# A change to a kernel

A Trainium2 kernel in Tile for eight cores. Each change is traced through the code before it is run; then its result is given, and at the end why.

## The inputs

From the reference program:

~~~python
kernel_name = 'mk_early_fusion_d1_tok_img768_r4_2cabc1'
~~~

The reference program's inputs, by name, type and shape, before any split over the cores:

~~~text
x: bfloat16 [8, 3, 96, 96]
txt: bfloat16 [8, 512, 192]
L0_tok_W: bfloat16 [192, 768]
L0_tok_b: bfloat16 [192]
L0_attn_Wq: bfloat16 [192, 192]
L0_attn_Wk: bfloat16 [192, 192]
L0_attn_Wv: bfloat16 [192, 192]
L0_attn_Wo: bfloat16 [192, 192]
L0_attn_gammas: bfloat16 [3]
L0_attn_gn_weight: bfloat16 [192]
L0_attn_gn_bias: bfloat16 [192]
L0_ffn_router_w: bfloat16 [16, 192]
L0_ffn_w1: bfloat16 [192, 3072]
L0_ffn_w2: bfloat16 [3072, 192]
~~~

## The kernel

This version passes the check below.

~~~python
import numpy as np
import ml_dtypes
from concourse import bass, mybir
from concourse.libnrt import get_dma_mask_from_physical, logical_to_physical_core_id, PhysicalAddress
BF = mybir.dt.bfloat16
F32 = mybir.dt.float32
AF = mybir.ActivationFunctionType
OP = mybir.AluOpType
AX = mybir.AxisListType
L = 548
NB = 5
D = 192
NW = 24
NP = 36
EPS = 1e-5
CA = 384
PS = bass.MemoryType.PSUM
def input_shard_spec():
    ax = ("core_a", "core_b", "hbm")
    return {"x": (ax, None, None, None), "txt": (ax, None, None)}
def _expert(w):
    return w if w < 8 else 8 + (w - 8) // 2
def kernel(tc, ins, outs):
    nc = tc.nc
    V, S, G, T, SP = nc.vector, nc.scalar, nc.gpsimd, nc.tensor, nc.sync
    out = outs[0]
    x = ins["x"]
    with (
        tc.tile_pool(name="const", bufs=1) as cp,
        tc.tile_pool(name="sb", bufs=3) as sb,
        tc.tile_pool(name="sbT", bufs=8) as sbT,
        tc.tile_pool(name="psS", bufs=3, space=PS) as psS,
        tc.tile_pool(name="psT", bufs=2, space=PS) as psT,
        tc.tile_pool(name="psO", bufs=1, space=PS) as psO,
        tc.tile_pool(name="psY", bufs=1, space=PS) as psY,
        tc.tile_pool(name="psX", bufs=1, space=PS) as psX,
    ):
        def bank(pool, dt=F32):
            return pool.tile([128, 512 if dt == F32 else 1024], dt, name="bank")
        ntmp = [0]
        def tmp(dt=F32):
            ntmp[0] += 1
            return bank((psO, psY)[ntmp[0] % 2], dt)
        def order(inst, prev):
            tc.add_manual_dep(inst.ins, prev.ins.name,
                              mybir.DependencyInfo(mybir.DependencyClass.NoSync, mybir.DependencyReason.DATA),
                              reason="order")
        pe_prev = [None]
        def pch(inst):
            if pe_prev[0] is not None:
                order(inst, pe_prev[0])
            pe_prev[0] = inst
            return inst
        ident = cp.tile([128, 128], BF, name="ident")
        h = cp.tile([128, NB, D], BF, name="h")
        hN = cp.tile([128, 4, D], BF, name="hN")
        wqk = cp.tile([128, 3, D], BF, name="wqk")
        wst = cp.tile([96, 2, 2, D], BF, name="wst")
        wtok = cp.tile([96, 2, 768], BF, name="wtok")
        patch = cp.tile([128, 768], BF, name="patch")
        patchT = cp.tile([128, 6, 128], BF, name="patchT")
        bb = cp.tile([NP, D], BF, name="bb")
        gam = cp.tile([128, 3], BF, name="gam")
        gnp = cp.tile([96, 2, 2], BF, name="gnp")
        rw = cp.tile([16, D], BF, name="rw")
        w1 = cp.tile([128, 2, 3072], BF, name="w1")
        w2 = cp.tile([128, NW, D], BF, name="w2")
        dist = cp.tile([128, L], F32, name="dist")
        dec = cp.tile([128, 3, L], F32, name="dec")
        sel = cp.tile([96, 2, 2, 96], BF, name="sel")
        vmask = cp.tile([128, 4, 128], BF, name="vmask")
        vone = cp.tile([128, 3 * 65], F32, name="vone")
        hd = lambda t: (96 * t + np.arange(96)) // 64
        sel_np = np.zeros((96, 2, 2, 96), np.float32)
        for t in range(2):
            for u in range(2):
                sel_np[:, t, u, :] = hd(t)[:, None] == hd(u)[None, :]
        vm_np = np.zeros((128, 4, 128), np.float32)
        for b in range(4):
            for i in range(5):
                if b < i:
                    vm_np[:, b, 36 + i] = 1.0
        vo_np = np.zeros((128, 3, 65), np.float32)
        vo_np[0:36, :, 64] = 1.0
        sel_d = nc.inline_tensor(sel_np.reshape(96, -1).astype(ml_dtypes.bfloat16), name="sel_c")
        vm_d = nc.inline_tensor(vm_np.reshape(128, -1).astype(ml_dtypes.bfloat16), name="vm_c")
        vo_d = nc.inline_tensor(vo_np.reshape(128, -1), name="vo_c")
        def wload(eng, k, name):
            eng.dma_start(out=wst[:, k, :, :], in_=ins[name][:, :].rearrange("(z p) d -> p z d", p=96))
        def xload(eng, i, c):
            eng.dma_start(out=patch[6 * i:6 * i + 6, 256 * c:256 * c + 256].rearrange("j (r q) -> j r q", r=16),
                          in_=x[0, c, 16 * i:16 * i + 16, :].rearrange("r (j q) -> j r q", q=16))
        S.preload_act_table_set("natural_log_exp_and_others")
        SP.dma_start(out=h[:, 0:4, :], in_=ins["txt"][0, :, :].rearrange("(p s) d -> p s d", s=4))
        SP.dma_start(out=wqk[:, 0, :], in_=ins["L0_attn_Wq"][0:128, :])
        SP.dma_start(out=wqk[:, 1, :], in_=ins["L0_attn_Wk"][0:128, :])
        SP.dma_start(out=wqk[0:64, 2, :], in_=ins["L0_attn_Wq"][128:192, :])
        SP.dma_start(out=wqk[64:128, 2, :], in_=ins["L0_attn_Wk"][128:192, :])
        wload(SP, 0, "L0_attn_Wv")
        S.dma_start(out=wtok[:], in_=ins["L0_tok_W"][:, :].rearrange("(z p) d -> p z d", p=96))
        G.memset(ident[:], 1.0)
        G.affine_select(out=ident[:], in_=ident[:], pattern=[[-1, 128]], compare_op=OP.is_equal,
                        fill=0.0, base=0, channel_multiplier=1)
        G.dma_start(out=gam[:], in_=ins["L0_attn_gammas"][:].partition_broadcast(128))
        G.iota(dist[:], pattern=[[1, L]], base=0, channel_multiplier=-1, allow_small_or_imprecise_dtypes=True)
        V.memset(patch[:], 0.0)
        V.memset(h[:, 4, :], 0.0)
        for n, (i, c) in enumerate([(i, c) for i in range(6) for c in range(3)]):
            xload(G if n % 5 in (1, 3) else SP, i, c)
        SP.dma_start(out=vmask[:].rearrange("p b c -> p (b c)"), in_=vm_d[:, :])
        SP.dma_start(out=bb[:], in_=ins["L0_tok_b"][:].partition_broadcast(NP))
        SP.dma_start(out=vone[:], in_=vo_d[:, :])
        wload(SP, 1, "L0_attn_Wo")
        SP.dma_start(out=hN[:, 0:2, :], in_=ins["txt"][0, 0:256, :].rearrange("(p s) d -> p s d", s=2))
        SP.dma_start(out=hN[:, 2:4, :], in_=ins["txt"][0, 256:512, :].rearrange("(s p) d -> p s d", p=128))
        SP.dma_start(out=rw[:], in_=ins["L0_ffn_router_w"][:, :])
        SP.dma_start(out=gnp[:, 0, :], in_=ins["L0_attn_gn_weight"][:].rearrange("(t p) -> p t", p=96))
        SP.dma_start(out=gnp[:, 1, :], in_=ins["L0_attn_gn_bias"][:].rearrange("(t p) -> p t", p=96))
        SP.dma_start(out=sel[:].rearrange("p a b c -> p (a b c)"), in_=sel_d[:, :])
        SP.dma_start(out=w1[:, 0, :], in_=ins["L0_ffn_w1"][0:128, :])
        SP.dma_start(out=w1[:, 1, :], in_=ins["L0_ffn_w1"][64:192, :])
        SP.dma_start(out=w2[:, 0:8, :], in_=ins["L0_ffn_w2"][0:1024, :].rearrange("(b p) d -> p b d", p=128))
        SP.dma_start(out=w2[:, 8:24, :].rearrange("p (b s) d -> p b s d", s=2),
                     in_=ins["L0_ffn_w2"][1024:3072, :].rearrange("(b p s) d -> p b s d", p=128, s=2))
        wT = cp.tile([96, 2, 576], BF, name="wT")
        woT = cp.tile([96, 2, D], BF, name="woT")
        rwT = cp.tile([128, 2, 16], BF, name="rwT")
        wtokT = cp.tile([128, 6, D], BF, name="wtokT")
        xn = cp.tile([128, NB, D], BF, name="xn")
        xnT = cp.tile([96, 2, 640], BF, name="xnT")
        qp = [cp.tile([128, 640], BF, name=f"qp{k}") for k in range(3)]
        kA = cp.tile([128, L], BF, name="kA")
        kB = cp.tile([128, L], BF, name="kB")
        va = cp.tile([128, NB, 3, 65], BF, name="va")
        wvp = cp.tile([96, 2, 3, 65], BF, name="wvp")
        lng = cp.tile([128, 3], F32, name="lng")
        epsb = cp.tile([128, 1], F32, name="epsb")
        onesm = cp.tile([128, 2], BF, name="onesm")
        oT = cp.tile([97, 2, 640], BF, name="oT")
        V.memset(epsb[:], EPS)
        V.memset(qp[0][64:128, :], 0.0)
        V.memset(qp[1][0:64, :], 0.0)
        V.memset(qp[2][0:64, :], 0.0)
        V.memset(qp[0][0:64, L:640], 0.0)
        V.memset(qp[1][64:128, L:640], 0.0)
        V.memset(qp[2][64:128, L:640], 0.0)
        V.memset(xnT[:, :, L:640], 0.0)
        G.memset(va[:, 0:4, :, 64:65], 1.0)
        G.memset(patchT[:], 0.0)
        G.memset(wvp[:, :, :, 64:65], 0.0)
        G.memset(rwT[0:64, 1, :], 0.0)
        G.memset(onesm[:], 1.0)
        G.memset(onesm[:, 1:2], 0.0)
        G.memset(onesm[0:NP, 1:2], 1.0)
        wd = [L - 128 * i for i in range(NB)]
        sd = [cp.tile([128, 3, wd[i] + 5], F32, name=f"sd{i}") for i in range(NB)]
        pw = [128 * (4 - i) + 128 for i in range(NB)]
        P = [cp.tile([128, 3, pw[i]], BF, name=f"P{i}") for i in range(NB)]
        for i in (3, 2, 1, 0, 4):
            G.memset(sd[i][:, :, wd[i]:wd[i] + 5], -1e30)
            if i:
                G.memset(sd[i][:, :, wd[i] + i:wd[i] + i + 1], 0.0)
            G.memset(P[i][:, :, wd[i] + 5:pw[i]], 0.0)
        st = cp.tile([128, NB, 6], F32, name="st")
        mv = cp.tile([128, NB, 2], F32, name="mv")
        rs = cp.tile([128, NB], F32, name="rs")
        def ln_stats(src, blocks, st, mv, rs):
            for b in blocks:
                V.bn_stats(out=st[:, b, :], in_=src(b))
                V.bn_aggr(out=mv[:, b, :], in_=st[:, b, :])
            b0, b1 = blocks[0], blocks[-1] + 1
            S.activation(out=rs[:, b0:b1], in_=mv[:, b0:b1, 1], func=AF.Ln, bias=epsb[:, 0:1])
            return S.activation(out=rs[:, b0:b1], in_=rs[:, b0:b1], func=AF.Exp, scale=-0.5)
        def ln_apply(eng, src, dst, b, mv, rs):
            return eng.tensor_scalar(out=dst[:, b, :], in0=src(b), scalar1=mv[:, b, 0:1], scalar2=rs[:, b:b + 1],
                              op0=OP.subtract, op1=OP.mult)
        hb = lambda b: h[:, b, :]
        rexp = ln_stats(hb, [0, 1, 2, 3], st, mv, rs)
        for t in range(2):
            pt = bank(psS, BF)
            for k in range(3):
                T.transpose(out=pt[0:96, 128 * k:128 * k + 128], in_=wqk[:, k, 96 * t:96 * t + 96], identity=ident[:])
            S.copy(out=wT[:, t, 0:384], in_=pt[0:96, 0:384])
        pt = tmp(BF)
        for t in range(2):
            for z in range(2):
                T.transpose(out=pt[0:96, 192 * t + 96 * z:192 * t + 96 * z + 96], in_=wst[:, 0, z, 96 * t:96 * t + 96],
                            identity=ident[0:96, 0:96])
        wvev = S.copy(out=wT[:, :, 384:576], in_=pt[0:96, 0:384].rearrange("d (t c) -> d t c", t=2))
        for b in range(4):
            lapply = ln_apply(V, hb, xn, b, mv, rs)
        for t in range(2):
            pt = bank(psT, BF)
            for b in range(4):
                xtr = T.transpose(out=pt[0:96, 128 * b:128 * b + 128], in_=xn[:, b, 96 * t:96 * t + 96], identity=ident[:])
            last_x = (V.tensor_copy if t else S.copy)(out=xnT[:, t, NP:L].rearrange("d (p s) -> d s p", s=4),
                                                      in_=pt[0:96, 0:512].rearrange("d (s p) -> d s p", s=4))
            if t == 0:
                xev = last_x
        for z in range(2):
            pt = tmp(BF)
            for k in range(3):
                for t in range(2):
                    order(T.transpose(out=pt[:, 192 * k + 96 * t:192 * k + 96 * t + 96],
                                      in_=wtok[:, t, 128 * (3 * z + k):128 * (3 * z + k) + 128],
                                      identity=ident[0:96, 0:96]), xtr)
            order(V.tensor_copy(out=wtokT[:, 3 * z:3 * z + 3, :], in_=pt[:, 0:576].rearrange("p (k d) -> p k d", k=3)), last_x)
        order(V.tensor_scalar(out=lng[:], in0=gam[:], scalar1=1e-18, scalar2=None, op0=OP.max), lapply)
        order(S.activation(out=lng[:], in_=lng[:], func=AF.Ln), wvev)
        for hh in range(3):
            order(S.activation(out=dec[:, hh, :], in_=dist[:], func=AF.Exp, scale=lng[:, hh:hh + 1]), xev)
        G.affine_select(out=dec[:, :, 0:128], in_=dec[:, :, 0:128], pattern=[[0, 3], [1, 128]], compare_op=OP.is_ge,
                        fill=0.0, base=0, channel_multiplier=-1)
        def qk(c0, c1):
            n = c1 - c0
            for g in range(3):
                pq = bank(psS) if n > 64 else tmp()
                for t in range(2):
                    T.matmul(out=pq[:, 0:n], lhsT=wT[:, t, 128 * g:128 * g + 128], rhs=xnT[:, t, c0:c1], start=t == 0, stop=t == 1)
                if g == 0:
                    V.tensor_scalar(out=qp[0][0:64, c0:c1], in0=pq[0:64, 0:n], scalar1=0.125, scalar2=None, op0=OP.mult)
                    V.tensor_scalar(out=qp[1][64:128, c0:c1], in0=pq[64:128, 0:n], scalar1=0.125, scalar2=None, op0=OP.mult)
                elif g == 1:
                    S.copy(out=kA[:, c0:c1], in_=pq[:, 0:n])
                else:
                    S.copy(out=kB[:, c0:c1], in_=pq[:, 0:n])
                    S.mul(out=qp[2][64:128, c0:c1], in_=pq[0:64, 0:n], mul=0.125)
        def vblk(b):
            pv = tmp()
            for t in range(2):
                T.matmul(out=pv[:, 0:D], lhsT=xnT[:, t, 128 * b:128 * b + 128], rhs=wT[:, t, 384:576], start=t == 0, stop=t == 1)
            (V.tensor_copy if b % 2 else S.copy)(out=va[:, b, :, 0:64], in_=pv[:, 0:D].rearrange("p (h e) -> p h e", h=3))
        qk(NP, L)
        for b in (3, 2, 1):
            vblk(b)
        for t in range(2):
            G.tensor_copy(out=wvp[:, t, :, 0:64], in_=wT[:, t, 384:576].rearrange("p (h e) -> p h e", h=3))
        G.memset(oT[96:97, 1, :], 1.0)
        px = bank(psX)
        pt = bank(psT, BF)
        for k in range(6):
            T.transpose(out=pt[:, 128 * k:128 * k + 128], in_=patch[:, 128 * k:128 * k + 128], identity=ident[:])
        V.tensor_copy(out=patchT[:, :, 0:NP], in_=pt[:, 0:768].rearrange("p (k c) -> p k c", k=6)[:, :, 0:NP])
        pe = tmp()
        for k in range(6):
            T.matmul(out=pe[:, 0:D], lhsT=patchT[:, k, :], rhs=wtokT[:, k, :], start=k == 0, stop=k == 5)
        V.tensor_tensor(out=h[0:NP, 4, :], in0=pe[0:NP, 0:D], in1=bb[:], op=OP.add)
        ln_stats(hb, [4], st, mv, rs)
        ln_apply(V, hb, xn, 4, mv, rs)
        pt = tmp(BF)
        for t in range(2):
            T.transpose(out=pt[0:96, 128 * t:128 * t + 128], in_=xn[:, 4, 96 * t:96 * t + 96], identity=ident[:])
        S.copy(out=xnT[:, :, 0:NP], in_=pt[0:96, 0:256].rearrange("d (t c) -> d t c", t=2)[:, :, 0:NP])
        vblk(0)
        pv = tmp()
        for b in range(4):
            T.matmul(out=pv[:, 0:195], lhsT=vmask[:, b, :], rhs=va[:, b, :, :].rearrange("p h e -> p (h e)"),
                     start=b == 0, stop=False)
        for t in range(2):
            T.matmul(out=pv[:, 0:195], lhsT=xnT[:, t, 512:640], rhs=wvp[:, t, :, :].rearrange("p h e -> p (h e)"),
                     start=False, stop=t == 1)
        V.tensor_tensor(out=va[:, 4, :, :].rearrange("p h e -> p (h e)"), in0=pv[:, 0:195], in1=vone[:], op=OP.add)
        qk(0, NP)
        pt = tmp(BF)
        for t in range(2):
            for z in range(2):
                T.transpose(out=pt[0:96, 192 * t + 96 * z:192 * t + 96 * z + 96],
                            in_=wst[:, 1, z, 96 * t:96 * t + 96], identity=ident[0:96, 0:96])
        S.copy(out=woT[:], in_=pt[0:96, 0:384].rearrange("d (t c) -> d t c", t=2))
        woP = cp.tile([96, 2, D], BF, name="woP")
        G.tensor_tensor(out=woP[:], in0=woT[:], in1=gnp[:, 0, :].unsqueeze(2).broadcast_to([96, 2, D]), op=OP.mult)
        pt = tmp(BF)
        for t in range(2):
            T.transpose(out=pt[:, 16 * t:16 * t + 16], in_=rw[:, 64 * t:64 * t + 128], identity=ident[0:16, 0:16])
        S.copy(out=rwT[:, 0, :], in_=pt[:, 0:16])
        S.copy(out=rwT[64:128, 1, :], in_=pt[64:128, 16:32])
        units = [(i, hh) for i in (3, 2, 1, 0, 4) for hh in range(3)]
        nms, pTs, pos = {}, {}, {}
        def stage_a(i, hh):
            w = wd[i]
            c0 = 128 * i
            if hh == 0:
                nms[i] = cp.tile([128, 4], F32, name=f"nm{i}")
            nm = nms[i]
            kk = kB if hh == 2 else kA
            parts = [(0, w)] if w <= 512 else [(0, 274), (274, w)]
            init = 0.0 if i else -3.0e38
            for z, (a0, a1) in enumerate(parts):
                sp_ = bank(psS)
                T.matmul(out=sp_[:, 0:a1 - a0], lhsT=qp[hh][:, c0:c0 + 128], rhs=kk[:, c0 + a0:c0 + a1], start=True, stop=True)
                k = hh if z == len(parts) - 1 else 3
                V.tensor_tensor_reduce(out=sd[i][:, hh, a0:a1], in0=sp_[:, 0:a1 - a0], in1=dec[:, hh, a0:a1], scale=1.0,
                                       scalar=init, op0=OP.mult, op1=OP.max, accum_out=nm[:, k:k + 1])
                init = nm[:, 3:4]
            V.tensor_scalar(out=nm[:, hh:hh + 1], in0=nm[:, hh:hh + 1], scalar1=-1.0, scalar2=None, op0=OP.mult)
            S.activation(out=P[i][:, hh, 0:w + 5], in_=sd[i][:, hh, :], func=AF.Exp, bias=nm[:, hh:hh + 1])
        def stage_b(i, hh):
            nj = NB - i
            pt = bank(psT, BF)
            for j in range(nj):
                T.transpose(out=pt[:, 128 * j:128 * j + 128], in_=P[i][:, hh, 128 * j:128 * j + 128], identity=ident[:])
            pT = sbT.tile([128, 640], BF, name="pT")
            (V.tensor_copy if hh == 1 else S.copy)(out=pT[:, 0:128 * nj], in_=pt[:, 0:128 * nj])
            pTs[i, hh] = pT
        def stage_c(i, hh):
            nj = NB - i
            if hh == 0:
                pos[i] = bank(psO)[:, 0:195].rearrange("p (h e) -> p h e", h=3)
            pov, pT = pos[i], pTs[i, hh]
            last = i == units[-1][0]
            ch = pch if last and hh == 2 else (lambda inst: inst)
            for j in range(nj):
                ch(T.matmul(out=pov[:, hh, :], lhsT=pT[:, 128 * j:128 * j + 128], rhs=va[:, i + j, hh, :], start=j == 0, stop=j == nj - 1))
            if hh < 2:
                return
            if last:
                warm(WARM[0])
            c0 = 128 * i
            rc = sb.tile([128, 3], F32, name="rc")
            V.reciprocal(out=rc[:], in_=pov[:, :, 64])
            ob = sb.tile([128, D], BF, name="ob")
            V.tensor_tensor(out=ob[:].rearrange("p (h e) -> p h e", h=3), in0=pov[:, :, 0:64],
                            in1=rc[:].unsqueeze(2).broadcast_to([128, 3, 64]), op=OP.mult)
            oq = sb.tile([128, D], BF, name="oq")
            (V if last else G).tensor_tensor(out=oq[:], in0=ob[:], in1=ob[:], op=OP.mult)
            mc = 1 if i == 4 else 0
            def sums(k, src):
                for t in range(2):
                    ch(T.matmul(out=px[0:96, 2 * t + k:2 * t + k + 1], lhsT=src[:, 96 * t:96 * t + 96], rhs=onesm[:, mc:mc + 1],
                                start=(i, k, t) == (units[0][0], 0, 0), stop=last, skip_group_check=True))
            def flip():
                ot = bank(psY, BF)[0:96, 0:256]
                for t in range(2):
                    ch(T.transpose(out=ot[:, 128 * t:128 * t + 128], in_=ob[:, 96 * t:96 * t + 96], identity=ident[:]))
                S.copy(out=oT[0:96, :, c0:c0 + 128], in_=ot.rearrange("d (t c) -> d t c", t=2))
            if last:
                sums(0, ob)
                sums(1, oq)
                flip()
            else:
                flip()
                sums(0, ob)
                sums(1, oq)
        WARM = (8, 4, 15, 24)
        wb = [None]
        def warm(n):
            if wb[0] is None:
                wb[0] = bank(psS)
            for _ in range(n):
                pch(T.matmul(out=wb[0][:, 0:128], lhsT=ident[:], rhs=ident[:], start=True, stop=True))
        LOOK = 6
        for u in units[:LOOK]:
            stage_a(*u)
        for n, u in enumerate(units):
            if n + LOOK < len(units):
                stage_a(*units[n + LOOK])
            stage_b(*u)
            if n:
                stage_c(*units[n - 1])
        stage_c(*units[-1])
        xn2 = cp.tile([128, NB, D], BF, name="xn2")
        xn2T = cp.tile([128, 2, 512], BF, name="xn2T")
        xn2P = cp.tile([128, 2, 128], BF, name="xn2P")
        h2p = cp.tile([NP, D], F32, name="h2p")
        gsum = cp.tile([96, 2, 2], BF, name="gsum")
        m2 = cp.tile([96, 2], F32, name="m2")
        ga = cp.tile([96, 2], F32, name="ga")
        gv = cp.tile([96, 2], F32, name="gv")
        gc = cp.tile([96, 2], BF, name="gc")
        woS = cp.tile([97, 2, D], BF, name="woS")
        st2 = cp.tile([128, NB, 6], F32, name="st2")
        mv2 = cp.tile([128, NB, 2], F32, name="mv2")
        rs2 = cp.tile([128, NB], F32, name="rs2")
        nmr = cp.tile([128, NB], F32, name="nmr")
        fT = cp.tile([128, 2, 128], BF, name="fT")
        G.memset(xn2[:, 4, :], 0.0)
        G.memset(fT[:], 0.0)
        G.memset(xn2P[:, :, NP:128], 0.0)
        acb = [bank(psT) for _ in range(2)]
        acc = [acb[b % 2][:, 256 * (b // 2):256 * (b // 2) + D] for b in range(4)]
        acc4 = px[:, 64:64 + D]
        for b in range(4):
            T.matmul(out=acc[b], lhsT=ident[:], rhs=hN[:, b, :], start=b < 2, stop=False, skip_group_check=True)
        RN = 1.0 / (64.0 * L)
        V.tensor_scalar(out=gsum[:].rearrange("p t k -> p (t k)"), in0=px[0:96, 0:4], scalar1=RN, scalar2=None, op0=OP.mult)
        pr = bank(psO)[:, 0:D]
        for t in range(2):
            pch(T.matmul(out=pr, lhsT=gnp[:, 1, t:t + 1].broadcast_to([96, 128]), rhs=woT[:, t, :], start=t == 0, stop=False,
                         skip_group_check=True))
        warm(WARM[1])
        pgv = px[0:96, 32:36].rearrange("p (u k) -> p u k", u=2)
        for u in range(2):
            for t in range(2):
                pch(T.matmul(out=pgv[:, u, :], lhsT=sel[:, t, u, :], rhs=gsum[:, t, :], start=t == 0, stop=t == 1))
        pch(T.matmul(out=acc4, lhsT=ident[:], rhs=h[:, 4, :], start=True, stop=False, skip_group_check=True))
        warm(WARM[2])
        S.activation(out=m2[:], in_=pgv[:, :, 0], func=AF.Square)
        for u in range(2):
            V.scalar_tensor_tensor(out=gv[:, u:u + 1], in0=pgv[:, u, 1:2], scalar=m2[:, u:u + 1], in1=m2[:, u:u + 1],
                                   op0=OP.max, op1=OP.subtract)
        S.activation(out=gv[:], in_=gv[:], func=AF.Ln, bias=epsb[0:96, 0:1])
        S.activation(out=gv[:], in_=gv[:], func=AF.Exp, scale=-0.5)
        igc = V.scalar_tensor_tensor(out=gc[:], in0=pgv[:, :, 0], scalar=-1.0, in1=gv[:], op0=OP.mult, op1=OP.mult)
        order(V.tensor_scalar(out=woS[0:96, 0, :], in0=woP[:, 0, :], scalar1=gv[:, 0:1], scalar2=None, op0=OP.mult), igc)
        S.mul(out=woS[0:96, 1, :], in_=woP[:, 1, :], mul=gv[:, 1:2])
        for t in range(2):
            pch(T.matmul(out=pr, lhsT=gc[:, t:t + 1].broadcast_to([96, 128]), rhs=woP[:, t, :], start=False, stop=t == 1,
                         skip_group_check=True))
        S.copy(out=woS[96:97, 1, :], in_=pr[96:97, :])
        for t in range(2):
            for b in range(4):
                ot = oT[0:96 + t, t, NP:L]
                ot = ot[:, 0:256].rearrange("d (p s) -> d s p", s=2)[:, b, :] if b < 2 else ot[:, 128 * b:128 * b + 128]
                pch(T.matmul(out=acc[b], lhsT=ot,
                             rhs=woS[0:96 + t, t, :], start=False, stop=t == 1, skip_group_check=True))
        for t in range(2):
            pch(T.matmul(out=acc4, lhsT=oT[0:96 + t, t, 0:128], rhs=woS[0:96 + t, t, :], start=False, stop=t == 1,
                         skip_group_check=True))
        warm(WARM[3])
        def rstd(b0, b1, n=128):
            S.activation(out=rs2[0:n, b0:b1], in_=mv2[0:n, b0:b1, 1], func=AF.Ln, bias=epsb[0:n, 0:1])
            return S.activation(out=rs2[0:n, b0:b1], in_=rs2[0:n, b0:b1], func=AF.Exp, scale=-0.5)
        rexp = []
        for p in range(2):
            for b in (2 * p, 2 * p + 1):
                order(V.bn_stats(out=st2[:, b, :], in_=acc[b]), igc)
            for b in (2 * p, 2 * p + 1):
                agg = V.bn_aggr(out=mv2[:, b, :], in_=st2[:, b, :])
            rexp.append(rstd(2 * p, 2 * p + 2))
        for p in range(2):
            b = 2 * p + 1
            i = V.scalar_tensor_tensor(out=nmr[:, b:b + 1], in0=mv2[:, b, 0:1], scalar=-1.0, in1=rs2[:, b:b + 1], op0=OP.mult, op1=OP.mult)
            order(i, agg)
            i = V.tensor_scalar(out=xn2[:, b - 1, :], in0=acc[b - 1], scalar1=mv2[:, b - 1, 0:1], scalar2=rs2[:, b - 1:b],
                                op0=OP.subtract, op1=OP.mult)
            if p == 0:
                order(V.bn_stats(out=st2[0:NP, 4, :], in_=acc4[0:NP, :]), i)
                V.bn_aggr(out=mv2[0:NP, 4, :], in_=st2[0:NP, 4, :])
            i = S.activation(out=xn2[:, b, :], in_=acc[b], func=AF.Identity, bias=nmr[:, b:b + 1], scale=rs2[:, b:b + 1])
            order(i, rexp[1])
        ex4 = rstd(4, 5, NP)
        for b in range(4):
            pt = bank(psS, BF)
            for t in range(2):
                pch(T.transpose(out=pt[:, 128 * t:128 * t + 128], in_=xn2[:, b, 64 * t:64 * t + 128], identity=ident[:]))
            xev = (S.copy if b == 2 else V.tensor_copy)(out=xn2T[:, :, 128 * b:128 * b + 128],
                                                       in_=pt[:, 0:256].rearrange("d (t c) -> d t c", t=2))
        cscrB = nc.dram_tensor("cscrB", [16, NP], BF)
        cscrA = nc.dram_tensor("cscrA", [8, 512], BF)
        combA = cp.tile([128, 16, 512], BF, name="combA")
        combB = cp.tile([128, 16, NP], BF, name="combB")
        def router(lhs, nb, early, lg, pc):
            lg = lg.rearrange("p (b e) -> p b e", b=nb)
            for k in range(nb):
                for t in range(2):
                    pch(T.matmul(out=lg[:, k, :], lhsT=lhs(t, k), rhs=rwT[:, t, :], start=early and t == 0, stop=t == 1,
                                 skip_group_check=True))
            yield
            m8 = cp.tile([128, nb, 8], F32, name=f"m8{nb}")
            th = cp.tile([128, nb, 16], F32, name=f"th{nb}")
            dn = cp.tile([128, nb, 16], F32, name=f"dn{nb}")
            mr = cp.tile([128, nb, 16], F32, name=f"mr{nb}")
            cb = cp.tile([128, 192], BF, name=f"cb{nb}")
            sm = cp.tile([128, nb], F32, name=f"sm{nb}")
            G.memset(cb[:], 0.0)
            for k in range(nb):
                V.max(out=m8[:, k, :], in_=lg[:, k, :])
            V.tensor_tensor(out=th[:], in0=lg, in1=m8[:, :, 0:1].broadcast_to([128, nb, 16]), op=OP.subtract)
            if early:
                ex = S.activation(out=th[:], in_=th[:], func=AF.Exp)
                order(gtab(), ex)
            else:
                ex = S.activation(out=th[:], in_=th[:], func=AF.Tanh, scale=0.5)
                order(ex, gtab())
            for k in range(nb):
                V.match_replace(out=mr[:, k, :], in_to_replace=m8[:, k, :], in_values=lg[:, k, :], imm_value=-3.0e38)
            V.tensor_tensor(out=mr[:], in0=mr[:], in1=lg, op=OP.is_lt)
            if not early:
                V.tensor_scalar(out=dn[:], in0=th[:], scalar1=-1.0, scalar2=1.0, op0=OP.mult, op1=OP.add)
                V.reciprocal(out=dn[:], in_=dn[:])
                V.scalar_tensor_tensor(out=mr[:], in0=th[:], scalar=1.0, in1=mr[:], op0=OP.add, op1=OP.mult)
                th = dn
            for k in range(nb):
                V.tensor_tensor_reduce(out=mr[:, k, :], in0=mr[:, k, :], in1=th[:, k, :], scale=1.0, scalar=0.0,
                                       op0=OP.mult, op1=OP.add, accum_out=sm[:, k:k + 1])
            V.reciprocal(out=sm[:], in_=sm[:])
            icb = V.tensor_tensor(out=cb[:, 0:16 * nb].rearrange("p (b e) -> p b e", b=nb), in0=mr[:],
                            in1=sm[:].unsqueeze(2).broadcast_to([128, nb, 16]), op=OP.mult)
            yield ex
            if early:
                pc = bank(psO, BF)
                for k in range(nb):
                    pch(T.transpose(out=pc[:, 128 * k:128 * k + 128], in_=cb[:, 16 * k:16 * k + 128], identity=ident[:]))
                n = 128 * nb
            else:
                n = NP
                pch(T.matmul(out=pc, lhsT=cb[:, 0:128], rhs=ident[:, 0:n], start=False, stop=True, skip_group_check=True))
            cT = cp.tile([16, n], BF, name=f"cT{nb}")
            yield cT, V.tensor_copy(out=cT[:], in_=pc[0:16, 0:n])
        gt = []
        def gtab():
            if not gt:
                gt.append(S.preload_act_table_set("gelu_apprx_tanh_and_others"))
                order(gt[0], ex4)
            return gt[0]
        lgb = bank(psO)
        rA = router(lambda t, k: xn2T[:, t, 128 * k:128 * k + 128], 4, True,
                    lgb[:, 0:64], None)
        next(rA)
        lnp = V.tensor_scalar(out=xn2[0:NP, 4, :], in0=acc4[0:NP, :], scalar1=mv2[0:NP, 4, 0:1], scalar2=rs2[0:NP, 4:5],
                              op0=OP.subtract, op1=OP.mult)
        osb = cp.tile([128, NB, D], BF, name="osb")
        hT = [cp.tile([128, 512], BF, name=f"hT{w}") for w in range(NW)]
        hP = [cp.tile([128, 12, NP], BF, name=f"hP{k}") for k in range(2)]
        seq6 = [{'S': psS, 'Y': psY, 'X': psX, 'O': psO}[c] for c in 'SSSYXSSOSYXSSOSYXSSOSYXS']
        nph = [0]
        def w1c(w, t):
            if w < 8:
                return lambda r0, r1: w1[r0:r1, t, 128 * w:128 * w + 128]
            e, s = (w - 8) // 2, (w - 8) % 2
            return lambda r0, r1: w1[r0:r1, t, 1024 + 256 * e:1280 + 256 * e].rearrange("p (q s) -> p q s", s=2)[:, :, s]
        def wide(w, out, rhs, start):
            t = w % 2
            pch(T.matmul(out=out, lhsT=w1c(w, t)(0, 128), rhs=rhs[:, t, :], start=start, stop=False, skip_group_check=True))
        def half(w, out, rhs):
            t = 1 - w % 2
            r0 = 64 * t
            pch(T.matmul(out=out, lhsT=w1c(w, t)(r0, r0 + 64), rhs=rhs[r0:r0 + 64, t, :], start=False, stop=True,
                         skip_group_check=True))
        def up(g, banks, after=None):
            ws = range(4 * g, 4 * g + 4)
            ph = {}
            for w in ws:
                ph[w] = bank(banks[nph[0] % len(banks)])
                nph[0] += 1
                wide(w, ph[w][:], xn2T, True)
            for w in ws:
                half(w, ph[w][:], xn2T)
            for w in ws:
                gi = S.activation(out=hT[w][:], in_=ph[w][:], func=AF.Gelu_apprx_tanh)
                order(gi, gtab())
                if after is not None:
                    order(gi, after)
        def gate(g, after=None):
            for w in range(4 * g, 4 * g + 4):
                i = (G if w % 4 == 2 and w < 20 else V).tensor_tensor(out=hT[w][:], in0=hT[w][:], in1=combA[:, _expert(w), :], op=OP.mult)
                if after is not None:
                    order(i, after)
        def down(ws, blocks):
            for w in ws:
                for b in blocks:
                    pch(T.matmul(out=acc[b], lhsT=hT[w][:, 128 * b:128 * b + 128], rhs=w2[:, w, :],
                                 start=False, stop=w == NW - 1, skip_group_check=True))
        up(0, seq6)
        next(rA)
        cTA, _ = next(rA)
        order(lnp, _)
        order(V.tensor_copy(out=h2p[:], in_=acc4[0:NP, :]), lnp)
        SP.dma_start(out=cscrA[:, :], in_=cTA[8:16, :])
        for e in range(10):
            if e % 5 < 4:
                k = e - e // 5
                SP.dma_start(out=combA[:, k, :], in_=cTA[k:k + 1, :].unsqueeze(1).broadcast_to([1, 128, 512]))
            else:
                k = 8 + 4 * (e // 5)
                SP.dma_start(out=combA[:, k:k + 4, :].rearrange("p e c -> p (e c)"),
                             in_=cscrA[k - 8:k - 4, :].rearrange("r c -> (r c)").partition_broadcast(128))
        gate(0)
        up(1, seq6)
        gate(1)
        ptp = acb[0][:].rearrange("p (u c) -> p u c", u=2)[:, :, D:D + NP]
        for t in range(2):
            pch(T.matmul(out=ptp[:, t, :], lhsT=xn2[:, 4, 64 * t:64 * t + 128], rhs=ident[:, 0:NP], start=False, stop=True,
                         skip_group_check=True))
        V.tensor_copy(out=xn2P[:, :, 0:NP], in_=ptp)
        rP = router(lambda t, k: xn2P[:, t, :], 1, False, acb[1][:, 192:208], acb[1][:, 448:448 + NP])
        up(2, seq6)
        next(rP)
        gate(2)
        down(range(0, 2), (0, 1))
        up(3, seq6, next(rP))
        gate(3)
        down(range(2, 6), (0, 1))
        up(4, seq6)
        gate(4)
        down(range(6, 10), (0, 1))
        cTP, _ = next(rP)
        SP.dma_start(out=cscrB[:, :], in_=cTP[:])
        SP.dma_start(out=combB[:].rearrange("p e c -> p (e c)"), in_=cscrB[:, :].rearrange("e c -> (e c)").partition_broadcast(128))
        down(range(10, 12), (0, 1))
        up(5, seq6)
        gate(5)
        down(range(12, 24), (0, 1))
        V.tensor_copy(out=osb[:, 0, :], in_=acc[0])
        S.copy(out=osb[:, 1, :], in_=acc[1])
        php = [bank(psS), bank(psS)]
        for w in range(NW):
            wide(w, php[w % 2][:, NP * (w // 2):NP * (w // 2) + NP], xn2P[:, :, 0:NP], w < 2)
        for w in range(NW):
            half(w, php[w % 2][:, NP * (w // 2):NP * (w // 2) + NP], xn2P[:, :, 0:NP])
        for k in range(2):
            S.activation(out=hP[k][:].rearrange("p w c -> p (w c)"), in_=php[k][:, 0:12 * NP], func=AF.Gelu_apprx_tanh)
            V.tensor_tensor(out=hP[k][:, 0:4, :], in0=hP[k][:, 0:4, :],
                            in1=combB[:, 0:8, :].rearrange("p (e k) c -> p e k c", k=2)[:, :, k, :], op=OP.mult)
            V.tensor_tensor(out=hP[k][:, 4:12, :], in0=hP[k][:, 4:12, :], in1=combB[:, 8:16, :], op=OP.mult)
        pf = bank(psY)
        def down_patch(ws):
            for w in ws:
                for c in range(2):
                    pch(T.matmul(out=pf[:, NP * c:NP * c + NP], lhsT=w2[:, w, 64 * c:64 * c + 128], rhs=hP[w % 2][:, w // 2, :],
                                 start=w == 0 and c == 0, stop=w == NW - 1, skip_group_check=True))
        down(range(NW), (2,))
        S.copy(out=osb[:, 2, :], in_=acc[2])
        down(range(NW), (3,))
        V.tensor_copy(out=osb[:, 3, :], in_=acc[3])
        down_patch(range(NW))
        S.copy(out=fT[:, :, 0:NP], in_=pf[:, 0:2 * NP].rearrange("p (c k) -> p c k", c=2))
        po = bank(psX)
        for c in range(2):
            pch(T.matmul(out=po[:, 128 * c:128 * c + 128 - 64 * c], lhsT=fT[:, c, :], rhs=ident[:, 64 * c:128], start=c == 0, stop=True,
                         skip_group_check=True))
        V.tensor_tensor(out=osb[0:NP, 4, :], in0=po[0:NP, 0:D], in1=h2p[:], op=OP.add)
        pieces = [(0, 2), (2, 3), (3, 4), (4, 5)]
        rows = [NP if b0 == 4 else 128 * (b1 - b0) for b0, b1 in pieces]
        ev = [cp.tile([128, 8, 2 * D], BF, name="ev0"), cp.tile([128, 8, D], BF, name="ev2"),
              nc.dram_tensor("ev3", [8, 128, D], BF), nc.dram_tensor("ev4", [8, NP, D], BF)]
        every = [e[:] for e in ev[0:2]] + [e[:, :, :] for e in ev[2:4]]
        with tc.collective(replica_groups=[list(range(8))], shared_outs=every, sems=len(pieces)) as cc:
            for arm in tc.SwitchCoreId([mybir.EngineType.Pool, mybir.EngineType.SP], n=128):
                rank = arm.logical % 8
                phys = [logical_to_physical_core_id(arm.logical - rank + r, arm.node_id_4) for r in range(8)]
                if rank:
                    pa = PhysicalAddress.from_phys(phys[0], node_id=arm.node_id_4)
                    mask = get_dma_mask_from_physical(phys[rank], phys[0])
                    for k, (b0, b1) in enumerate(pieces):
                        n = NP if b0 == 4 else 128
                        dst = ev[k][:, rank, :] if k < 2 else ev[k][rank, :, :]
                        cc.remote_dma(dst, osb[0:n, b0:b1, :].rearrange("p b d -> p (b d)"),
                                      remote_sem=cc.sems[k], pid=pa.pnc, routing_id=pa.rid, dma_engine_mask=mask)
                else:
                    cc.wait_entry_barrier(synchronizes=every)
                    tot = sum(bin(get_dma_mask_from_physical(phys[r], phys[0])).count("1") for r in range(1, 8))
                    for k, (b0, b1) in enumerate(pieces):
                        n = NP if b0 == 4 else 128
                        t0 = 0 if b0 == 4 else NP + 128 * b0
                        t1 = t0 + rows[k]
                        q = 4 if b0 == 4 else 16
                        SP.dma_start(out=out[0, t0:t1, :].rearrange("(p b) d -> p b d", p=n), in_=osb[0:n, b0:b1, :])
                        cc.wait_inc(cc.sems[k], tot, acquire=[every[k]])
                        if k < 2:
                            SP.dma_start(out=out[1:8, t0:t1, :].rearrange("r (p s) d -> p r (s d)", p=128), in_=ev[k][:, 1:8, :])
                        else:
                            SP.dma_start(out=out[1:8, t0:t1, :].rearrange("r (q t) d -> r q (t d)", q=q),
                                         in_=ev[k][1:8, :, :].rearrange("r (q t) d -> r q (t d)", q=q))
~~~

## The check

Each version is built for the chip and then run in the instruction-level simulator with its race detector on. The run must end, and the outputs must be finite and agree with the reference within bounds. A version can fail by a data race, a semaphore race, a deadlock, NaN or inf, wrong values, a read of memory that it has not written, or a refusal by the build. The simulator fills memory that was never written with NaN and refuses most reads of bytes that still belong to an earlier tile. Tile gives a tile its slot at its first write; tiles of one tag take their slots in the order in which the code first writes them, while other ready work may be reordered; a deadlock over slots is found when the kernel is built.

## Change 1, to the kernel above

~~~diff
--- before.py
+++ after.py
@@ -453,7 +453,7 @@
             lg = lg.rearrange("p (b e) -> p b e", b=nb)
             for k in range(nb):
                 for t in range(2):
-                    pch(T.matmul(out=lg[:, k, :], lhsT=lhs(t, k), rhs=rwT[:, t, :], start=early and t == 0, stop=t == 1,
+                    pch(T.matmul(out=lg[:, k, :], lhsT=lhs(t, k), rhs=rwT[:, t, :], start=t == 0, stop=t == 1,
                                  skip_group_check=True))
             yield
             m8 = cp.tile([128, nb, 8], F32, name=f"m8{nb}")
@@ -494,7 +494,7 @@
                 n = 128 * nb
             else:
                 n = NP
-                pch(T.matmul(out=pc, lhsT=cb[:, 0:128], rhs=ident[:, 0:n], start=False, stop=True, skip_group_check=True))
+                pch(T.matmul(out=pc, lhsT=cb[:, 0:128], rhs=ident[:, 0:n], start=True, stop=True, skip_group_check=True))
             cT = cp.tile([16, n], BF, name=f"cT{nb}")
             yield cT, V.tensor_copy(out=cT[:], in_=pc[0:16, 0:n])
         gt = []
@@ -512,7 +512,7 @@
         osb = cp.tile([128, NB, D], BF, name="osb")
         hT = [cp.tile([128, 512], BF, name=f"hT{w}") for w in range(NW)]
         hP = [cp.tile([128, 12, NP], BF, name=f"hP{k}") for k in range(2)]
-        seq6 = [{'S': psS, 'Y': psY, 'X': psX, 'O': psO}[c] for c in 'SSSYXSSOSYXSSOSYXSSOSYXS']
+        seq6 = [{'S': psS, 'Y': psY, 'X': psX, 'O': psO}[c] for c in 'SSSYSSOSYSSOSYSSOSYSXSOS']
         nph = [0]
         def w1c(w, t):
             if w < 8:
@@ -557,23 +557,21 @@
         order(lnp, _)
         order(V.tensor_copy(out=h2p[:], in_=acc4[0:NP, :]), lnp)
         SP.dma_start(out=cscrA[:, :], in_=cTA[8:16, :])
-        for e in range(10):
-            if e % 5 < 4:
-                k = e - e // 5
+        for k in (0, 1, 2, 3, 4, 5, 8, 6, 7, 12):
+            if k < 8:
                 SP.dma_start(out=combA[:, k, :], in_=cTA[k:k + 1, :].unsqueeze(1).broadcast_to([1, 128, 512]))
             else:
-                k = 8 + 4 * (e // 5)
                 SP.dma_start(out=combA[:, k:k + 4, :].rearrange("p e c -> p (e c)"),
                              in_=cscrA[k - 8:k - 4, :].rearrange("r c -> (r c)").partition_broadcast(128))
         gate(0)
         up(1, seq6)
         gate(1)
-        ptp = acb[0][:].rearrange("p (u c) -> p u c", u=2)[:, :, D:D + NP]
-        for t in range(2):
-            pch(T.matmul(out=ptp[:, t, :], lhsT=xn2[:, 4, 64 * t:64 * t + 128], rhs=ident[:, 0:NP], start=False, stop=True,
+        ptp = px[:, 384:384 + 2 * NP].rearrange("p (u c) -> p u c", u=2)
+        for t in range(2):
+            pch(T.matmul(out=ptp[:, t, :], lhsT=xn2[:, 4, 64 * t:64 * t + 128], rhs=ident[:, 0:NP], start=True, stop=True,
                          skip_group_check=True))
         V.tensor_copy(out=xn2P[:, :, 0:NP], in_=ptp)
-        rP = router(lambda t, k: xn2P[:, t, :], 1, False, acb[1][:, 192:208], acb[1][:, 448:448 + NP])
+        rP = router(lambda t, k: xn2P[:, t, :], 1, False, px[:, 256:272], px[:, 320:320 + NP])
         up(2, seq6)
         next(rP)
         gate(2)
@@ -593,7 +591,7 @@
         down(range(12, 24), (0, 1))
         V.tensor_copy(out=osb[:, 0, :], in_=acc[0])
         S.copy(out=osb[:, 1, :], in_=acc[1])
-        php = [bank(psS), bank(psS)]
+        php = [bank(psY), bank(psS)]
         for w in range(NW):
             wide(w, php[w % 2][:, NP * (w // 2):NP * (w // 2) + NP], xn2P[:, :, 0:NP], w < 2)
         for w in range(NW):
@@ -603,7 +601,7 @@
             V.tensor_tensor(out=hP[k][:, 0:4, :], in0=hP[k][:, 0:4, :],
                             in1=combB[:, 0:8, :].rearrange("p (e k) c -> p e k c", k=2)[:, :, k, :], op=OP.mult)
             V.tensor_tensor(out=hP[k][:, 4:12, :], in0=hP[k][:, 4:12, :], in1=combB[:, 8:16, :], op=OP.mult)
-        pf = bank(psY)
+        pf = bank(psX)
         def down_patch(ws):
             for w in ws:
                 for c in range(2):
@@ -615,7 +613,7 @@
         V.tensor_copy(out=osb[:, 3, :], in_=acc[3])
         down_patch(range(NW))
         S.copy(out=fT[:, :, 0:NP], in_=pf[:, 0:2 * NP].rearrange("p (c k) -> p c k", c=2))
-        po = bank(psX)
+        po = bank(psS)
         for c in range(2):
             pch(T.matmul(out=po[:, 128 * c:128 * c + 128 - 64 * c], lhsT=fT[:, c, :], rhs=ident[:, 64 * c:128], start=c == 0, stop=True,
                          skip_group_check=True))
~~~

### Trace

1. The hunks in order.
 - Router logits: `start=early and t == 0` becomes `start=t == 0`. This touches `lg`.
 - Router transpose: `pc` now has `start=True`.
 - `seq6`: a new string of 24 pool letters over psS (3 slots) and psY, psX, psO (1 slot each).
 - combA loads: a new order of k.
 - `ptp`: moves from `acb[0]` to `px[:, 384:456]`, with `start=True`.
 - rP: `lg` and `pc` move from `acb[1]` to `px[:, 256:272]` and `px[:, 320:356]`.
 - `php[0]` moves from psS to psY.
 - `pf` moves from psY to psX.
 - `po` moves from psX to psS.

2. Router `start`. For rA `early` is True, so the flag is unchanged. For rP nb=1: t=0 writes `px[:, 256:272]` with start, and t=1 adds. Start clears the written bits of the bank over the written quadrants; the first matmul then sets bits on its 16 columns, and the second accumulates there. The next question is whether any other group is open in px at that time. The `acc4` group ended with the `oT` matmuls at `stop=t == 1`, the sums in columns 0:4 and `pgv` in 32:36 are finished, and both `ptp` matmuls are complete groups earlier in the pch chain. Nothing later accumulates onto a cleared bit, and the Trainium skill's PSUM page says that start clears bits, not data.

3. `ptp`. Both trips use `start=True`: t=0 writes 384:420 and t=1 writes 420:456. The second start clears the bits of the first's columns, but nothing adds there, so the data stand. M is 128 because `xn2[:, 4, 64t:64t+128]` has 128 columns, so all 128 partitions that `V.tensor_copy(out=xn2P[:, :, 0:NP], in_=ptp)` reads are written. The view splits 72 columns as u=2, c=36, which matches `xn2P[:, :, 0:36]`. The end column 456 lies within 512.

4. Could `ptp` meet the readers of `acc4` in the same bank? `lnp` and the `h2p` copy read `acc4[0:NP, :]`, and both are written before gate(0), hence before `ptp`. They are accesses of the same tile `px`, and Tile serializes two engines on one bank of one tensor, so PE waits for both. The lhsT itself also needs `lnp`, which writes `xn2[0:NP, 4, :]`; rows 36 to 127 come from `G.memset(xn2[:, 4, :], 0.0)`. The columns 64:256, 256:272, 320:356 and 384:456 are disjoint. Ordered.

5. `pc` for rP: one matmul, `lhsT=cb[:, 0:128]`, writes 36 columns on 128 partitions, and the copy takes `pc[0:16, 0:36]`. With start the values overwrite, whatever was there. The readers of `lg` (`V.max`, the subtract, `match_replace`, `is_lt`) all feed `cb`, so they are finished when this matmul issues. Each takes only one tensor from PSUM.

6. Lifetime of `px` in psX, one slot. The string is SSSY SSOS YSSO SYSS OSYS XSOS, 24 letters, in groups of four. The only X is index 20, the first bank of up(5). The last access of px is the cT copy in `cTP, _ = next(rP)`, which stands after down(6..10), before up(5). rP's steps are: first next after up(2) (logits), second as the argument of up(3), third before up(5). So the w=20 wide waits on a copy whose inputs all stand earlier in the PE chain. A wait against chain order would deadlock here; this one points backwards.

7. Slots inside a group, since all four wides precede any half or gelu. S counts are 3, 3, 2, 3, 2, 2, never above 3. Y counts are 1, 0, 1, 1, 1, 0. O counts are 0, 1, 1, 0, 1, 1. X appears once, in the last group. No group needs more slots than its pool has. Group 1 reuses the three S slots after the gelus of w=0, 1, 2, which depend only on halves earlier in the chain and on `gtab()`. O at index 6 follows `lgb` and rA's `pc`, both read out by the second and third next(rA), before up(1).

8. Could the gelus of up(3), held behind `after`, close a cycle? `after` is rP's Tanh, which needs the logits in px, issued on PE right after up(2) is created. The logits need `xn2P`, whose copy needs `ptp`, before up(2). Group 3's wides use S and Y slots freed by groups 1 and 2, whose gelus do not wait on the Tanh. No cycle.

9. acb. Formerly scratch stood in its gaps; now only `acc` uses it. The bits that `ident` × `hN` set on the acc columns remain, and the px starts are in another bank. `down` with `start=False` adds as before.

10. combA. The list 0,1,2,3,4,5,8,6,7,12 gives eight single rows 0..7, then rows 8:12 from `cscrA[0:4]` and 12:16 from `cscrA[4:8]`. All 16 experts are covered once; `_expert` runs from 0 to 15. The cscrA write stands before both reads, and Tile tracks it. Complete.

11. The tail.
 - `php[0]` in psY follows w=18; start falls at w=0 for `php[0]` and w=1 for `php[1]`, the first writer of each bank. The last column is 36·11+36 = 432. The first write to `php[1]` comes after w=23's, in code order.
 - `pf` in psX follows w=20; its c=1 first write finds clear bits and overwrites.
 - `po` in psS is the next S tile after `php[1]`; three slots leave one free once the w=21 gelu is done. Its columns are 0:128 and 128:192, with start only at c=0, which suits the fresh bank.

 The reader of `pf` is on S and the reader of `po` is on V. No later tile claims their banks.

12. Weighing. No fault has been met. The riskiest new access is the rP scratch in px held across up(2) to up(4); it is closed by the new `seq6` string, whose only X at index 20 falls after `cTP, _ = next(rP)`, and by the `acc4` reads `lnp` and `h2p` standing before `ptp`. The forecast is a pass.

Verdict before the run: it passes the check (chance of passing: 92 in 100).

### Result

The version passed the check.

## Why change 1 passed

A near version deadlocked:

~~~text
concourse.bass_interp.DeadlockException: Deadlock detected!
Tile bank_1041 (needed by I-1042, InstMatmult from kernel.py::524) is waiting for a slot of tag 'bank' (without tag= or offset=, a tile's tag is its name) of pool 'psX' (bufs=1); all of that tag's slots are held by bank_335.
If the tiles on a line above must be live at the same time, raise bufs= for their tag or give some of them another tag.
Core 0, ins I-1044, InstMatmult from kernel.py::524 deadlocked waiting for instruction I-1042, InstMatmult from kernel.py::524 to start in instruction I-1044
[cut]
~~~

From that version to this one:

~~~diff
--- before.py
+++ after.py
@@ -513,5 +513,5 @@
         hT = [cp.tile([128, 512], BF, name=f"hT{w}") for w in range(NW)]
         hP = [cp.tile([128, 12, NP], BF, name=f"hP{k}") for k in range(2)]
-        seq6 = [{'S': psS, 'Y': psY, 'X': psX, 'O': psO}[c] for c in 'SSSYSSOSYSSOSYSSXOSYSSXO']
+        seq6 = [{'S': psS, 'Y': psY, 'X': psX, 'O': psO}[c] for c in 'SSSYSSOSYSSOSYSSOSYSXSOS']
         nph = [0]
         def w1c(w, t):
~~~

The scratch of the router `rP` now lives in `px`, the one slot of `psX` (`bufs=1`). That keeps `px` alive until `cTP, _ = next(rP)`, where the `pc` matmul and the `cT` copy are made, after `up(4)`. Before the change `px` was last read by the `h2p` copy ahead of `up(1)`, so an X at index 4 was harmless.

The new `seq6` has one X, index 20, the first bank of `up(5)`. Its wide matmul waits for matmuls that stand earlier in the `pch` chain and for reads of their results, the last of which is the `cT` copy.

The near version differs only in that string: its X letters stand at 16 and 22. Index 16 is the first bank of `up(4)`. That wide needs the slot of `px`, whose release needs the `pc` matmul, which `pch` orders after that wide: a cycle. The message shows it: `bank_1041`, needed by matmul I-1042, waits for `psX`, held by `bank_335`. The message names line 524, which by the hunk's line numbers is the matmul in `wide`. The first `psX` tile that `wide` fills in the near version is the index-16 one, and the only `psX` tile before it is `px`, so I-1042 is the index-16 wide and `bank_335` is `px`.

The deciding rule is that a one-slot pool admits a new tile only after the last access to the old one; together with the code's `pch` order it gives the wait that the message reports. Whether chip results match was not run.

The trace in hindsight. Step 6 decided it: it places the only X at index 20, after the last access of `px`, and says that a wait against chain order would deadlock. The near version is that case, with X at 16. Step 7's group counts recount correctly: S 3, 3, 2, 3, 2, 2; Y 1, 0, 1, 1, 1, 0; O 0, 1, 1, 0, 1, 1. Step 8's group 3 slots also hold: indices 12 to 15 are S, Y, S, S, reusing those of 7, 8, 9 and 10. The pass settles, in the simulator, the doubts of steps 2 to 5 over the start flags and shared columns in `px`, and the tail reuse in step 11.

To carry over. When scratch moves into a tile of a one-slot pool, find that tile's new last access in the forced engine order and check that the pool's next tile is first written after it.
